# A change to a kernel

A Trainium2 kernel in Tile. Each change is traced through the code before it is run; then its result is given, and at the end why.

## The inputs

From the reference program:

~~~python
kernel_name = 'mk_decoder_postln_d2_seqx_r4_9e67c5'
~~~

The reference program's inputs, by name, type and shape:

~~~text
x: float32 [16, 128, 256]
ctx_1024: float32 [16, 128, 256]
fside_BxSxS2_0: float32 [16, 128, 128]
mask_SxS2_ik0: int32 [128, 128]
L0_attn_gate_norm_w: float32 [256]
L0_attn_gate_w: float32 [8, 256]
L0_attn_shared_gate_w: float32 [1024, 256]
L0_attn_shared_down_w: float32 [256, 512]
L0_attn_expert_gate_w: float32 [8, 1024, 256]
L0_attn_expert_down_w: float32 [8, 256, 512]
L0_xattn_Wq: float32 [256, 256]
L0_xattn_bq: float32 [256]
L0_xattn_Wk: float32 [256, 256]
L0_xattn_bk: float32 [256]
L0_xattn_Wv: float32 [256, 256]
L0_xattn_bv: float32 [256]
L0_xattn_Wo: float32 [256, 256]
L0_xattn_bo: float32 [256]
L0_xattn_distance_scaling: float32 []
L0_ffn_kernel: float32 [256, 256]
L0_ffn_bias: float32 [256]
L0_ffn_a: float32 [256, 16]
L0_ffn_b: float32 [16, 256]
L1_attn_norm_w: float32 [256]
L1_attn_in_proj_w: float32 [256, 1288]
L1_attn_conv_w: float32 [768, 4]
L1_attn_conv_b: float32 [768]
L1_attn_dt_bias: float32 [8]
L1_attn_A_log: float32 [8]
L1_attn_D: float32 [8]
L1_attn_ssm_norm_w: float32 [512]
L1_attn_out_proj_w: float32 [512, 256]
L1_attn_scorer_w1: float32 [256, 64]
L1_attn_scorer_w2: float32 [64, 1]
L1_attn_summ_w: float32 [256, 64]
L1_attn_q_w: float32 [256, 64]
L1_attn_k_w: float32 [64, 64]
L1_attn_v_w: float32 [64, 256]
L1_attn_gate_w: float32 [512, 256]
L1_xattn_W_q: float32 [256, 1024]
L1_xattn_W_k: float32 [256, 1024]
L1_xattn_W_v: float32 [256, 1024]
L1_xattn_W_o: float32 [1024, 256]
L1_ffn_gate_w: float32 [8, 256]
L1_ffn_w_gate: float32 [8, 1024, 256]
L1_ffn_w_up: float32 [8, 1024, 256]
L1_ffn_w_down: float32 [8, 256, 1024]
~~~

## The kernel

This version passes the check below. Parts that the changes do not touch are left out, as marked.

~~~python
from contextlib import ExitStack
from types import SimpleNamespace
import concourse.bass as bass
import concourse.tile as tile
from concourse import mybir
from concourse.masks import make_identity
F32 = mybir.dt.float32
F16 = mybir.dt.float16
BF16 = mybir.dt.bfloat16
I32 = mybir.dt.int32
U32 = mybir.dt.uint32
AF = mybir.ActivationFunctionType
ALU = mybir.AluOpType
AX = mybir.AxisListType
PSUM = bass.MemoryType.PSUM
DRAM = bass.MemoryType.DRAM
P = 128
NB = 16
D = 256
KD = D // P
MAGIC = 12582912.0
class Kernel:
    def __init__(self, tc, ins, ctx):
        self.tc, self.nc, self.ins = tc, tc.nc, ins
        nc = self.nc
        self.const = ctx.enter_context(tc.tile_pool(name="const", bufs=1))
        self.x = [self.new(self.const, [P, D], F32, f"x{b}") for b in range(NB)]
        self.ident = self.new(self.const, [P, P], F32, "ident")
        make_identity(nc, self.ident)
        self.identb = self.new(self.const, [P, P], BF16, "identb")
        nc.vector.tensor_copy(self.identb, self.ident)
        self.ones = self.new(self.const, [P, P], F32, "ones")
        nc.vector.memset(self.ones, 1.0)
        self.upper = self.new(self.const, [P, P], F32, "upper")
        nc.gpsimd.affine_select(
            out=self.upper, in_=self.ones, compare_op=ALU.is_ge, fill=0.0, base=0,
            pattern=[[1, P]], channel_multiplier=-1,
        )
        self.lower = self.new(self.const, [P, P], F32, "lower")
        nc.gpsimd.affine_select(
            out=self.lower, in_=self.ones, compare_op=ALU.is_gt, fill=0.0, base=0,
            pattern=[[-1, P]], channel_multiplier=1,
        )
        self.mhalf = self.new(self.const, [P, 16], F32, "mhalf")
        nc.gpsimd.memset(self.mhalf, -0.5)
        self.iota = self.new(self.const, [P, 64], F32, "iota")
        nc.gpsimd.iota(
            self.iota, pattern=[[1, 64]], base=0, channel_multiplier=0,
            allow_small_or_imprecise_dtypes=True,
        )
    def new(self, pool, shape, dtype, tag, bufs=None):
        return pool.tile(shape, dtype, name=tag, tag=tag, bufs=bufs)
    def load(self, pool, name, shape, src=None, rearr=None, **kw):
        t = self.new(pool, shape, F32, name)
        src = self.ins[name] if src is None else src
        self.nc.sync.dma_start(t, src.rearrange(rearr, **kw) if rearr else src)
        return t
    def rows(self, pool, name, n):
        t = self.new(pool, [P, n], F32, name)
        self.nc.sync.dma_start(t, self.ins[name].partition_broadcast(P))
        return t
    def rsqrt(self, pool, out, sums, scale, eps, tag):
        n = out.shape[-1]
        t = self.new(pool, [P, n], F32, tag)[: out.shape[0]]
        self.nc.gpsimd.tensor_scalar(t, sums, scale, eps, ALU.mult, ALU.add)
        self.nc.gpsimd.tensor_tensor(out, t, self.mhalf[: out.shape[0], :n], ALU.pow)
    def layernorm(self, pool, out, r):
        nc = self.nc
        st = self.new(pool, [P, 6], F32, "ln_st")
        nc.vector.bn_stats(st, r)
        mv = self.new(pool, [P, 2], F32, "ln_mv")
        nc.vector.bn_aggr(mv, st)
        rs = self.new(pool, [P, 1], F32, "ln_rs")
        self.rsqrt(pool, rs, mv[:, 1:2], 1.0, 1e-5, "ln_t")
        nc.vector.tensor_scalar(out, r, mv[:, 0:1], rs, ALU.subtract, ALU.mult)
    def transposed(self, ps, dst, tiles, tag, scale=None):
        nc = self.nc
        for k in range(dst.shape[1]):
            pt = self.new(ps, [P, 512], F32, tag)
            for i, t in enumerate(tiles):
                nc.tensor.transpose(pt[:, i * P:(i + 1) * P], t[:, k * P:(k + 1) * P], self.ident)
            n = len(tiles) * P
            if scale is not None:
                nc.vector.tensor_scalar(dst[:, k, :], pt[:, :n], scale[:, k:k + 1], None, ALU.mult)
            else:
                nc.scalar.copy(dst[:, k, :], pt[:, :n])
NE = 8
CAP = 320
FF = 512
CHUNKS = [(0, 128), (128, 128), (256, 64)]
def stage0(K, ahead):
    tc, nc = K.tc, K.nc
    x = K.x
    with ExitStack() as ctx:
        wp = ctx.enter_context(tc.tile_pool(name="s0_w", bufs=2))
        keep = ctx.enter_context(tc.tile_pool(name="s0_keep", bufs=1))
        work = ctx.enter_context(tc.tile_pool(name="s0_work", bufs=2))
        small = ctx.enter_context(tc.tile_pool(name="s0_small", bufs=4))
        dram = ctx.enter_context(tc.tile_pool(name="s0_dram", bufs=1, space=DRAM))
        ps = ctx.enter_context(tc.tile_pool(name="s0_ps", bufs=2, space=PSUM))
        for b in range(NB):
            nc.sync.dma_start(x[b], K.ins["x"][b])
        y_dram = K.new(dram, [NE * CAP, D], F32, "y_dram")
        def weights(e):
            out = []
            for name, nk, n in (("gate", 2, 2 * FF), ("down", 4, D)):
                w = K.new(wp, [P, nk, n], F32, f"w_{name}")
                nc.sync.dma_start(w, K.ins[f"w_{name}"][e].rearrange("(k p) n -> p k n", p=P))
                wf = w.rearrange("p k n -> p (k n)")
                t = K.new(wp, [P, nk * n], F32, "w_t")
                acc = K.new(small, [P, 1], F32, f"w_acc_{name}")
                nc.scalar.activation(t, wf, AF.Abs, accum_out=acc)
                tot = K.new(ps, [P, 1], F32, "ps_s")
                nc.tensor.matmul(tot, K.ones, acc, start=True, stop=True)
                mean = K.new(small, [P, 1], F32, f"w_mean_{name}")
                nc.vector.tensor_scalar(mean, tot, 1.0 / (P * nk * n), 1e-5, ALU.mult, ALU.max)
                s = K.new(small, [P, 1], F32, f"w_s_{name}")
                nc.vector.reciprocal(s, mean)
                back = K.new(small, [P, 1], F32, f"w_back_{name}")
                nc.vector.tensor_scalar(back, mean, 1.0 / 127.0, None, ALU.mult)
                q = K.new(wp, [P, nk, n], BF16, f"q_{name}")
                qf = q.rearrange("p k n -> p (k n)")
                t = K.new(wp, [P, nk * n], F32, "w_t")
                nc.vector.tensor_scalar(t, wf, s, 1.0, ALU.mult, ALU.min)
                nc.gpsimd.tensor_scalar(t, t, -1.0, MAGIC, ALU.max, ALU.add)
                nc.vector.tensor_scalar(qf, t, MAGIC, None, ALU.subtract)
                out += [q, back]
            return out
        ss = K.new(keep, [P, NB], F32, "ss")
        am = K.new(keep, [P, NB], F32, "am")
        for b in range(NB):
            junk = K.new(work, [P, D], F32, "junk")
            nc.scalar.activation(junk, x[b], AF.Square, accum_out=ss[:, b:b + 1])
            nc.vector.tensor_reduce(am[:, b:b + 1], x[b], AX.X, ALU.max, apply_absolute_value=True)
        rs_bit = K.new(keep, [P, NB], F32, "rs_bit")
        K.rsqrt(small, rs_bit, ss, 1.0 / D, 1e-8, "rs_t")
        rs_gate = K.new(keep, [P, NB], F32, "rs_gate")
        K.rsqrt(small, rs_gate, ss, 1.0 / D, 1e-6, "rs_t")
        a = K.new(keep, [P, NB], F32, "a")
        nc.vector.tensor_tensor(a, am, rs_bit, ALU.mult)
        nc.vector.tensor_scalar(a, a, 1e-5, None, ALU.max)
        sc = K.new(keep, [P, NB], F32, "sc")
        nc.vector.reciprocal(sc, a)
        nc.vector.tensor_scalar(sc, sc, 127.0, None, ALU.mult)
        xq = K.new(keep, [P, NB, D], BF16, "xq")
        for b in range(NB):
            t = K.new(work, [P, D], F32, "xq_t")
            nc.vector.tensor_scalar(t, x[b], rs_bit[:, b:b + 1], sc[:, b:b + 1], ALU.mult, ALU.mult)
            nc.vector.tensor_scalar(xq[:, b, :], t, MAGIC, MAGIC, ALU.add, ALU.subtract)
        a3 = K.new(keep, [P, NB, 3], BF16, "a3")
        rest = a
        for i in range(3):
            nc.vector.tensor_copy(a3[:, :, i], rest)
            if i < 2:
                r = K.new(small, [P, NB], F32, "a_rest")
                nc.vector.tensor_tensor(r, rest, a3[:, :, i], ALU.subtract)
                rest = r
        xT = K.new(work, [P, KD, NB * P], F32, "xT", bufs=1)
        nc.scalar.dma_start(xT, K.ins["xT"].rearrange("(k p) n -> p k n", p=P))
        gw = K.load(keep, "gate_wT", [P, KD, NE], rearr="(k p) e -> p k e", p=P)
        gn = K.load(keep, "gate_norm_w", [P, KD], rearr="(k p) -> p k", p=P)
        for k in range(KD):
            nc.vector.tensor_scalar(gw[:, k, :], gw[:, k, :], gn[:, k:k + 1], None, ALU.mult)
        lg_ps = K.new(ps, [P, NB, NE], F32, "ps_s")
        for b in range(NB):
            for k in range(KD):
                nc.tensor.matmul(
                    lg_ps[:, b, :], xT[:, k, b * P:(b + 1) * P], gw[:, k, :],
                    start=(k == 0), stop=(k == KD - 1),
                )
        W3 = [P, NB, NE]
        def over(v):
            return v.unsqueeze(2).to_broadcast(W3)
        pr = K.new(keep, W3, F32, "pr")
        nc.vector.tensor_tensor(pr, lg_ps, over(rs_gate), ALU.mult)
        softmax8(K, small, pr)
        W4 = [P, NB, NE, NE]
        before = K.new(keep, [P, NE, NE], F32, "before")
        nc.gpsimd.affine_select(
            out=before, in_=K.ones[:, :NE * NE].rearrange("p (e j) -> p e j", j=NE),
            compare_op=ALU.is_gt, fill=0.0, base=0, pattern=[[1, NE], [-1, NE]], channel_multiplier=0,
        )
        me, other = pr.unsqueeze(3).to_broadcast(W4), pr.unsqueeze(2).to_broadcast(W4)
        gt = K.new(work, W4, F32, "rank_gt", bufs=1)
        nc.vector.tensor_tensor(gt, other, me, ALU.is_gt)
        eq = K.new(work, W4, F32, "rank_eq", bufs=1)
        nc.vector.tensor_tensor(eq, other, me, ALU.is_equal)
        nc.vector.tensor_tensor(eq, eq, before.unsqueeze(1).to_broadcast(W4), ALU.mult)
        nc.vector.tensor_tensor(gt, gt, eq, ALU.add)
        rank = K.new(keep, W3, F32, "rank")
        nc.vector.tensor_reduce(rank, gt, AX.X, ALU.add)
        sel = K.new(keep, W3, F32, "sel")
        nc.vector.tensor_scalar(sel, pr, 0.0, None, ALU.is_gt)
        top = K.new(keep, W3, F32, "top")
        nc.vector.tensor_scalar(top, rank, 2.0, None, ALU.is_lt)
        nc.vector.tensor_tensor(sel, sel, top, ALU.mult)
        cum = K.new(ps, W3, F32, "ps_s")
        nc.tensor.matmul(cum, K.upper, sel, start=True, stop=False)
        for b in range(NB - 1):
            n = NB - 1 - b
            nc.tensor.matmul(
                cum[:, b + 1:, :], K.ones, sel[:, b, :].unsqueeze(1).to_broadcast([P, n, NE]),
                start=False, stop=(b == NB - 2),
            )
        pos = K.new(keep, W3, F32, "pos")
        nc.vector.tensor_copy(pos, cum)
        kept = K.new(keep, W3, F32, "kept")
        nc.vector.tensor_scalar(kept, pos, float(CAP), None, ALU.is_le)
        nc.vector.tensor_tensor(kept, kept, sel, ALU.mult)
        nc.vector.tensor_tensor(pos, pos, kept, ALU.mult)
        nc.vector.tensor_scalar(pos, pos, 1.0, None, ALU.subtract)
        wk = K.new(keep, W3, F32, "wk")
        nc.vector.tensor_tensor(wk, pr, kept, ALU.mult)
        eoff = K.new(keep, [P, NE], F32, "eoff")
        nc.gpsimd.iota(
            eoff, pattern=[[CAP, NE]], base=0, channel_multiplier=0,
            allow_small_or_imprecise_dtypes=True,
        )
        row = K.new(keep, W3, F32, "row")
        nc.vector.tensor_tensor(row, pos, eoff.unsqueeze(1).to_broadcast(W3), ALU.add)
        nc.vector.tensor_tensor(row, row, kept, ALU.mult)
        idx, wt = [], []
        for k in range(2):
            is_k = K.new(small, W3, F32, "is_k")
            nc.vector.tensor_scalar(is_k, rank, float(k), None, ALU.is_equal)
            t = K.new(small, W3, F32, "pick")
            nc.vector.tensor_tensor(t, is_k, row, ALU.mult)
            f = K.new(small, [P, NB], F32, "idx_f")
            nc.vector.tensor_reduce(f, t, AX.X, ALU.add)
            i = K.new(keep, [P, NB], U32, f"idx{k}")
            nc.vector.tensor_copy(i, f)
            t = K.new(small, W3, F32, "pick")
            nc.vector.tensor_tensor(t, is_k, wk, ALU.mult)
            w = K.new(keep, [P, NB], F32, f"wt{k}")
            nc.vector.tensor_reduce(w, t, AX.X, ALU.add)
            idx.append(i)
            wt.append(w)
        slots = K.new(keep, [P, CAP], F16, "slots")
        nc.gpsimd.iota(
            slots, pattern=[[1, CAP]], base=0, channel_multiplier=0,
            allow_small_or_imprecise_dtypes=True,
        )
        def mlp(xqT, a_col, n, w):
            qg, bg, qd, bd = w
            s1 = K.new(small, [P, 1], F32, "m_s1")[:n]
            nc.vector.tensor_scalar(s1, a_col, bg[:n], None, ALU.mult)
            pg = K.new(ps, [P, FF], F32, "ps_g")[:n]
            py = K.new(ps, [P, FF], F32, "ps_y")[:n]
            for k in range(KD):
                nc.tensor.matmul(pg, xqT[:, k, :], qg[:, k, :FF], start=(k == 0), stop=(k == KD - 1))
            for k in range(KD):
                nc.tensor.matmul(py, xqT[:, k, :], qg[:, k, FF:], start=(k == 0), stop=(k == KD - 1))
            sg = K.new(work, [P, FF], F32, "m_sg")[:n]
            nc.scalar.activation(sg, pg, AF.Silu, scale=s1)
            h = K.new(work, [P, FF], F32, "m_h")[:n]
            nc.vector.scalar_tensor_tensor(h, py, s1, sg, ALU.mult, ALU.mult)
            ss = K.new(small, [P, 1], F32, "m_ss")[:n]
            nc.scalar.activation(sg, h, AF.Square, accum_out=ss)
            am = K.new(small, [P, 1], F32, "m_am")[:n]
            nc.vector.tensor_reduce(am, h, AX.X, ALU.max, apply_absolute_value=True)
            rs = K.new(small, [P, 1], F32, "m_rs")[:n]
            K.rsqrt(small, rs, ss, 1.0 / FF, 1e-8, "m_rt")
            a2 = K.new(small, [P, 1], F32, "m_a2")[:n]
            nc.vector.tensor_scalar(a2, am, rs, 1e-5, ALU.mult, ALU.max)
            s2 = K.new(small, [P, 1], F32, "m_s2")[:n]
            nc.vector.reciprocal(s2, a2)
            nc.vector.tensor_scalar(s2, s2, 127.0, None, ALU.mult)
            s3 = K.new(small, [P, 1], F32, "m_s3")[:n]
            nc.vector.tensor_scalar(s3, a2, bd[:n], None, ALU.mult)
            nc.vector.tensor_scalar(h, h, rs, s2, ALU.mult, ALU.mult)
            hq = K.new(work, [P, FF], BF16, "m_hq")[:n]
            nc.vector.tensor_scalar(hq, h, MAGIC, MAGIC, ALU.add, ALU.subtract)
            pt = K.new(ps, [P, 4, P], BF16, "ps_t")
            for k in range(4):
                nc.tensor.transpose(pt[:, k, :n], hq[:, k * P:(k + 1) * P], K.identb[:n, :n])
            hT = K.new(work, [P, 4, P], BF16, "m_hT")
            nc.scalar.copy(hT[:, :, :n], pt[:, :, :n])
            po = K.new(ps, [P, D], F32, "ps_s")[:n]
            for k in range(4):
                nc.tensor.matmul(po, hT[:, k, :n], qd[:, k, :], start=(k == 0), stop=(k == 3))
            return po, s3
        w = weights(NE)
        ahead()
        for b in range(NB):
            pt = K.new(ps, [P, 4, P], BF16, "ps_t")
            for k in range(KD):
                nc.tensor.transpose(pt[:, k, :], xq[:, b, k * P:(k + 1) * P], K.identb)
            xqT = K.new(work, [P, KD, P], BF16, "xqT")
            nc.scalar.copy(xqT, pt[:, :KD, :])
            po, s = mlp(xqT, a[:, b:b + 1], P, w)
            nc.vector.scalar_tensor_tensor(x[b], po, s, x[b], ALU.mult, ALU.add)
        for e in range(NE):
            w = weights(e)
            hot = K.new(work, [P, NB, CAP], BF16, "hot")
            for b in range(NB):
                nc.vector.tensor_scalar(hot[:, b, :], slots, pos[:, b, e:e + 1], None, ALU.is_equal)
            xeT = K.new(work, [P, KD, CAP], BF16, "xeT")
            for k in range(KD):
                pg = K.new(ps, [P, FF], F32, "ps_g" if k else "ps_y")
                for b in range(NB):
                    nc.tensor.matmul(
                        pg[:, :CAP], xq[:, b, k * P:(k + 1) * P], hot[:, b, :],
                        start=(b == 0), stop=(b == NB - 1),
                    )
                nc.scalar.copy(xeT[:, k, :], pg[:, :CAP])
            for c0, n in CHUNKS:
                pa = K.new(ps, [P, 3], F32, "ps_s")[:n]
                for b in range(NB):
                    nc.tensor.matmul(
                        pa, hot[:, b, c0:c0 + n], a3[:, b, :], start=(b == 0), stop=(b == NB - 1),
                    )
                ae = K.new(small, [P, 1], F32, "ae")[:n]
                nc.vector.tensor_reduce(ae, pa, AX.X, ALU.add)
                po, s = mlp(xeT[:, :, c0:c0 + n], ae, n, w)
                y = K.new(work, [P, D], F32, "y")[:n]
                nc.scalar.mul(y, po, s)
                nc.sync.dma_start(y_dram[e * CAP + c0:e * CAP + c0 + n, :], y)
        for b in range(NB):
            for k in range(2):
                g = K.new(work, [P, D], F32, f"g{k}")
                nc.gpsimd.indirect_dma_start(
                    out=g[:], out_offset=None, in_=y_dram[:],
                    in_offset=bass.IndirectOffsetOnAxis(ap=idx[k][:, b:b + 1], axis=0),
                )
                nc.vector.scalar_tensor_tensor(x[b], g, wt[k][:, b:b + 1], x[b], ALU.mult, ALU.add)
            K.layernorm(small, x[b], x[b])
def softmax8(K, small, pr):
    nc = K.nc
    m = K.new(small, [P, NB], F32, "sm_m")
    nc.vector.tensor_reduce(m, pr, AX.X, ALU.max)
    nc.vector.tensor_tensor(pr, pr, m.unsqueeze(2).to_broadcast([P, NB, NE]), ALU.subtract)
    nc.scalar.activation(pr, pr, AF.Exp)
    s = K.new(small, [P, NB], F32, "sm_s")
    nc.vector.tensor_reduce(s, pr, AX.X, ALU.add)
    nc.vector.reciprocal(s, s)
    nc.vector.tensor_tensor(pr, pr, s.unsqueeze(2).to_broadcast([P, NB, NE]), ALU.mult)
NH = 16
HD = 16
def load1(K, pool):
    w = SimpleNamespace()
    w.q, w.k, w.v, w.o = (
        K.load(pool, n, [P, KD, D], rearr="(k p) n -> p k n", p=P)
        for n in ("l0x_WqT", "l0x_WkT", "l0x_WvT", "l0x_WoT")
    )
    w.bq, w.bk = (K.load(pool, n, [P, KD], rearr="(k p) -> p k", p=P) for n in ("l0x_bq", "l0x_bk"))
    w.bv, w.bo = (K.rows(pool, n, D) for n in ("l0x_bv", "l0x_bo"))
    w.dist = K.load(pool, "dist", [P, NB, P], rearr="b q k -> q b k")
    w.scale = K.rows(pool, "dist_scale", 1)
    return w
def stage1(K, w, ctxT):
    tc, nc = K.tc, K.nc
    x = K.x
    with ExitStack() as ctx:
        keep = ctx.enter_context(tc.tile_pool(name="s1_keep", bufs=1))
        grp = ctx.enter_context(tc.tile_pool(name="s1_grp", bufs=2))
        work = ctx.enter_context(tc.tile_pool(name="s1_work", bufs=2))
        small = ctx.enter_context(tc.tile_pool(name="s1_small", bufs=4))
        ps = ctx.enter_context(tc.tile_pool(name="s1_ps", bufs=2, space=PSUM))
        bias = w.dist
        tiny = K.new(keep, [P, 1], F32, "tiny")
        nc.vector.memset(tiny, 1e-9)
        nds = K.new(keep, [P, 1], F32, "nds")
        nc.vector.tensor_scalar(nds, w.scale, -1.0, None, ALU.mult)
        nc.vector.tensor_tensor(nds, nds, w.scale, ALU.min)
        for g in range(4):
            bg = bias[:, 4 * g:4 * g + 4, :]
            nc.scalar.activation(bg, bg, AF.Ln, bias=tiny)
            nc.gpsimd.tensor_scalar(bg, bg, nds, 1.0, ALU.mult, ALU.mult)
        pi = K.new(keep, [P, 1], I32, "pi")
        nc.gpsimd.iota(pi, pattern=[[0, 1]], base=0, channel_multiplier=1)
        nc.vector.tensor_scalar(pi, pi, 4, 1, ALU.logical_shift_right, ALU.bitwise_and)
        odd = K.new(keep, [P, 1], F32, "odd")
# ... lines 373 to 375 left out
        for g in range(4):
            cols = slice(g * 512, g * 512 + 512)
            xT = K.new(grp, [P, KD, 512], F32, "xT")
            K.transposed(ps, xT, x[4 * g:4 * g + 4], "ps_m")
            qT = K.new(grp, [P, KD, 512], F32, "qT")
            kT = [K.new(grp, [P, KD, 512], F32, f"kT{j}") for j in range(2)]
# ... lines 382 to 391 left out
            for b in range(4 * g, 4 * g + 4):
# ... lines 393 to 433 left out
                K.layernorm(small, x[b], r)
def attend(K, small, ps, s, scale):
    nc = K.nc
    m = K.new(small, [P, NH], F32, "at_m")
    for i in range(2):
        mine = slice(8 * i, 8 * i + 8)
# ... lines 440 to 445 left out
        pt = K.new(ps, [P, 4, P], F32, "ps_t")
# ... lines 447 to 452 left out
def load2(K, pool):
    w = SimpleNamespace()
    w.kernel = K.load(pool, "l0f_kernel", [P, KD, D], rearr="(k p) n -> p k n", p=P)
    w.aT = K.load(pool, "l0f_aT", [16, D])
    w.b = K.load(pool, "l0f_b", [16, D])
    w.bias = K.rows(pool, "l0f_bias", D)
    return w
def stage2(K, wts):
    tc, nc = K.tc, K.nc
    x = K.x
    with ExitStack() as ctx:
        work = ctx.enter_context(tc.tile_pool(name="s2_work", bufs=3))
        small = ctx.enter_context(tc.tile_pool(name="s2_small", bufs=4))
        ps = ctx.enter_context(tc.tile_pool(name="s2_ps", bufs=2, space=PSUM))
        w = wts.kernel
        am = K.new(small, [P, 1], F32, "am")
        nc.vector.tensor_reduce(am, w, AX.XY, ALU.max, apply_absolute_value=True)
# ... lines 470 to 475 left out
        scale = K.new(small, [P, 1], F32, "scale")
# ... lines 477 to 479 left out
        wf = w.rearrange("p k n -> p (k n)")
# ... lines 481 to 497 left out
SH = 8
SP = 64
DI = SH * SP
NST = 128
CONV = DI + 2 * NST
CG = CONV // P
TAPS = 4
SLOTS = 50
SUM = 64
# ... lines 507 to 521 left out
    w.gate = K.load(pool, "l1a_gate_w", [P, 2 * KD, D], rearr="(k p) n -> p k n", p=P)
    return w
def stage3(K, w):
    tc, nc = K.tc, K.nc
    with ExitStack() as ctx:
        keep = ctx.enter_context(tc.tile_pool(name="s3_keep", bufs=1))
# ... lines 528 to 539 left out
def ssm(K, w, m):
    tc, nc = K.tc, K.nc
    x = K.x
    with ExitStack() as ctx:
        grp = ctx.enter_context(tc.tile_pool(name="s3_grp", bufs=2))
        work = ctx.enter_context(tc.tile_pool(name="s3_work", bufs=2))
        small = ctx.enter_context(tc.tile_pool(name="s3_small", bufs=2))
        ps = ctx.enter_context(tc.tile_pool(name="s3_ps", bufs=2, space=PSUM))
        ss = K.new(grp, [P, NB], F32, "ss", bufs=1)
# ... lines 549 to 551 left out
        rs = K.new(grp, [P, NB], F32, "rs", bufs=1)
        K.rsqrt(small, rs, ss, 1.0 / D, 1e-5, "rs_t")
        for g in range(4):
# ... lines 555 to 579 left out
            W = [P, 4, SH]
# ... lines 581 to 679 left out
def memory(K, w, m):
    tc, nc = K.tc, K.nc
    x = K.x
    with ExitStack() as ctx:
        one = ctx.enter_context(tc.tile_pool(name="s3m_one", bufs=1))
        work = ctx.enter_context(tc.tile_pool(name="s3m_work", bufs=2))
        small = ctx.enter_context(tc.tile_pool(name="s3m_small", bufs=4))
        dram = ctx.enter_context(tc.tile_pool(name="s3m_dram", bufs=1, space=DRAM))
        ps = ctx.enter_context(tc.tile_pool(name="s3m_ps", bufs=2, space=PSUM))
# ... lines 689 to 694 left out
        row = K.new(one, [P, NB, P], F32, "row")
# ... lines 696 to 722 left out
        nc.tensor.matmul(ptot, K.ones, sums, start=True, stop=True)
# ... lines 724 to 730 left out
        iota = K.iota[:, :SLOTS]
# ... lines 732 to 752 left out
        W = [P, NB, SLOTS]
# ... lines 754 to 801 left out
HK = 64
NC = NH * HK // P
AV = [(0, 6), (6, 5), (11, 5)]
def load4(K, pool):
    w = SimpleNamespace()
    w.q, w.k, w.v = (
        K.load(pool, n, [P, KD, NH * HK], rearr="(k p) n -> p k n", p=P)
        for n in ("l1x_W_q", "l1x_W_k", "l1x_W_v")
    )
    w.o = K.load(pool, "l1x_W_o", [P, NC, D], rearr="(k p) n -> p k n", p=P)
    w.mask = K.new(pool, [P, P], I32, "mask")
    K.nc.sync.dma_start(w.mask, K.ins["mask"])
    return w
def stage4(K, w, ctxT):
    tc, nc = K.tc, K.nc
    x = K.x
    with ExitStack() as ctx:
        keep = ctx.enter_context(tc.tile_pool(name="s4_keep", bufs=1))
        grp = ctx.enter_context(tc.tile_pool(name="s4_grp", bufs=2))
        work = ctx.enter_context(tc.tile_pool(name="s4_work", bufs=2))
        small = ctx.enter_context(tc.tile_pool(name="s4_small", bufs=4))
        ps = ctx.enter_context(tc.tile_pool(name="s4_ps", bufs=2, space=PSUM))
# ... lines 824 to 827 left out
        G = 2
# ... lines 829 to 897 left out
TOK = 32
FI = 1024
def load5(K, pool, e):
    w = SimpleNamespace()
    w.gate, w.up, w.down = (
        K.load(pool, n, [P, nk, m], src=K.ins[n][e], rearr="(k p) n -> p k n", p=P)
        for n, nk, m in (("l1f_gateT", KD, FI), ("l1f_upT", KD, FI), ("l1f_downT", FI // P, D))
    )
    return w
def stage5(K, wp, ready, out):
    tc, nc = K.tc, K.nc
    x = K.x
    with ExitStack() as ctx:
        keep = ctx.enter_context(tc.tile_pool(name="s5_keep", bufs=1))
        work = ctx.enter_context(tc.tile_pool(name="s5_work", bufs=2))
        small = ctx.enter_context(tc.tile_pool(name="s5_small", bufs=4))
        ps = ctx.enter_context(tc.tile_pool(name="s5_ps", bufs=2, space=PSUM))
        gw = K.load(keep, "l1f_gate_wT", [P, KD, NE], rearr="(k p) e -> p k e", p=P)
        pa = K.new(ps, [P, NB, NE], F32, "ps_y")
# ... lines 917 to 924 left out
        pt = K.new(ps, [P, P], F32, "ps_y")
# ... lines 926 to 928 left out
        for _ in range(TOK // 8):
# ... lines 930 to 932 left out
        sel = K.new(keep, [P, P], F32, "sel")
        nc.vector.tensor_scalar(sel, left, 0.0, None, ALU.is_lt)
        cum = K.new(keep, [P, P], F32, "cum")
# ... lines 936 to 938 left out
        pt = K.new(ps, [P, P], F32, "ps_y")
        nc.tensor.transpose(pt, cum, K.ident)
        pos = K.new(keep, [P, NB, NE], F32, "pos")
        nc.vector.tensor_copy(pos.rearrange("p b e -> p (b e)"), pt)
        W = [P, NE, 4, TOK]
        xin = K.new(keep, [P, KD, NE, NB * TOK], F32, "xin")
        back = K.new(keep, [P, 4, NE, P], F32, "back")
# ... lines 946 to 1008 left out
def decoder(tc, ins, out):
    with ExitStack() as ctx:
        K = Kernel(tc, ins, ctx)
        def pool(stack, name, **kw):
            return stack.enter_context(tc.tile_pool(name=name, **{"bufs": 1, **kw}))
# ... lines 1014 to 1018 left out
                def ahead():
                    w.ctxT = K.load(shared, "ctxT", [P, KD, NB * P], rearr="(k p) n -> p k n", p=P)
                    w.one, w.two = load1(K, p12), load2(K, p12)
# ... lines 1022 to 1036 left out
    def T(a):
        return np.ascontiguousarray(np.swapaxes(a, -1, -2))
# ... lines 1039 to 1072 left out
def kernel(**inputs):
# ... lines 1074 to 1077 left out
    ins = {
        n[len("in_"):-len("_dram")]: nc.dram_tensor(n, v.shape, mybir.dt.from_np(v.dtype), kind="ExternalInput").ap()
        for n, v in arrays.items()
    }
    out = nc.dram_tensor("out_0_dram", (NB, P, D), F32, kind="ExternalOutput").ap()
# ... lines 1083 to 1087 left out
~~~

## The check

Each version is built for the chip and then run in the instruction-level simulator with its race detector on. The run must end, and the outputs must be finite and agree with the reference within bounds. A version can fail by a data race, a semaphore race, a deadlock, NaN or inf, wrong values, a read of memory that it has not written, or a refusal by the build. The simulator fills memory that was never written with NaN and refuses most reads of bytes that still belong to an earlier tile. Tile gives a tile its slot at its first write; tiles of one tag take their slots in the order in which the code first writes them, while other ready work may be reordered; a deadlock over slots is found when the kernel is built. The race detector takes semaphore waits and drains, with what follows from them, as order. Queue order serves between TensorE's matmuls and transposes, except in the row-tile case below; on another engine it does not order a compute instruction's write after an earlier compute instruction's read, whatever the distance. It also counts as data races, when nothing orders them, two engines on one PSUM bank and 32-partition quadrant, reads included; two matmuls from different row tiles of one tiling mode into one bank and quadrant; and two Pool instructions in which different Q7 cores both read or both write the same 16 partitions, the cores being counted from each operand's start partition. A wait on an engine's compute instruction covers its earlier compute instructions. Most reads of SBUF or PSUM bytes last written under another tensor's name are refused, padding included.

## Change 1, to the kernel above

~~~diff
--- before.py
+++ after.py
@@ -87,7 +87,8 @@
 NE = 8
 CAP = 320
 FF = 512
-CHUNKS = [(0, 128), (128, 128), (256, 64)]
+PAIR = 2 * CAP
+QW = D + 8
 def stage0(K, ahead):
     tc, nc = K.tc, K.nc
     x = K.x
@@ -100,38 +101,45 @@
         ps = ctx.enter_context(tc.tile_pool(name="s0_ps", bufs=2, space=PSUM))
         for b in range(NB):
             nc.sync.dma_start(x[b], K.ins["x"][b])
-        y_dram = K.new(dram, [NE * CAP, D], F32, "y_dram")
+        magic = K.new(keep, [P, 1], F32, "magic")
+        nc.vector.memset(magic, MAGIC)
+        parts = K.new(keep, [P, 2], F32, "parts")
+        nc.vector.memset(parts[:, 0:1], 1.0 / (D * 2 * FF))
+        nc.vector.memset(parts[:, 1:2], 1.0 / (D * FF))
         def weights(e):
-            out = []
-            for name, nk, n in (("gate", 2, 2 * FF), ("down", 4, D)):
-                w = K.new(wp, [P, nk, n], F32, f"w_{name}")
-                nc.sync.dma_start(w, K.ins[f"w_{name}"][e].rearrange("(k p) n -> p k n", p=P))
-                wf = w.rearrange("p k n -> p (k n)")
-                t = K.new(wp, [P, nk * n], F32, "w_t")
-                acc = K.new(small, [P, 1], F32, f"w_acc_{name}")
-                nc.scalar.activation(t, wf, AF.Abs, accum_out=acc)
-                tot = K.new(ps, [P, 1], F32, "ps_s")
-                nc.tensor.matmul(tot, K.ones, acc, start=True, stop=True)
-                mean = K.new(small, [P, 1], F32, f"w_mean_{name}")
-                nc.vector.tensor_scalar(mean, tot, 1.0 / (P * nk * n), 1e-5, ALU.mult, ALU.max)
-                s = K.new(small, [P, 1], F32, f"w_s_{name}")
-                nc.vector.reciprocal(s, mean)
-                back = K.new(small, [P, 1], F32, f"w_back_{name}")
-                nc.vector.tensor_scalar(back, mean, 1.0 / 127.0, None, ALU.mult)
-                q = K.new(wp, [P, nk, n], BF16, f"q_{name}")
-                qf = q.rearrange("p k n -> p (k n)")
-                t = K.new(wp, [P, nk * n], F32, "w_t")
-                nc.vector.tensor_scalar(t, wf, s, 1.0, ALU.mult, ALU.min)
-                nc.gpsimd.tensor_scalar(t, t, -1.0, MAGIC, ALU.max, ALU.add)
-                nc.vector.tensor_scalar(qf, t, MAGIC, None, ALU.subtract)
-                out += [q, back]
-            return out
+            w = K.new(wp, [P, 3, 4 * D], F32, "w")
+            nc.sync.dma_start(w[:, :2, :], K.ins["w_gate"][e].rearrange("(k p) n -> p k n", p=P))
+            nc.sync.dma_start(
+                w[:, 2, :].rearrange("p (k n) -> p k n", n=D), K.ins["w_down"][e].rearrange("(k p) n -> p k n", p=P),
+            )
+            wf = w.rearrange("p k n -> p (k n)")
+            gate, down = slice(0, 2 * 4 * D), slice(2 * 4 * D, 3 * 4 * D)
+            acc = K.new(small, [P, 2], F32, "w_acc")
+            q = K.new(wp, [P, 3, 4 * D], BF16, "q", bufs=5)
+            qf = q.rearrange("p k n -> p (k n)")
+            nc.scalar.activation(qf[:, gate], wf[:, gate], AF.Abs, accum_out=acc[:, 0:1])
+            nc.vector.tensor_reduce(acc[:, 1:2], wf[:, down], AX.X, ALU.add, apply_absolute_value=True)
+            tot = K.new(ps, [P, 2], F32, "ps_o")
+            nc.tensor.matmul(tot, K.ones, acc, start=True, stop=True)
+            mean = K.new(small, [P, 2], F32, "w_mean")
+            nc.vector.tensor_tensor(mean, tot, parts, ALU.mult)
+            nc.vector.tensor_scalar(mean, mean, 1e-5, None, ALU.max)
+            s = K.new(small, [P, 2], F32, "w_s")
+            nc.vector.reciprocal(s, mean)
+            back = K.new(small, [P, 2], F32, "w_back", bufs=10)
+            nc.vector.tensor_scalar(back, mean, 1.0 / 127.0, None, ALU.mult)
+            nc.scalar.activation(wf[:, gate], wf[:, gate], AF.Identity, scale=s[:, 0:1], bias=magic)
+            nc.scalar.activation(wf[:, down], wf[:, down], AF.Identity, scale=s[:, 1:2], bias=magic)
+            nc.vector.tensor_scalar(qf, wf, MAGIC, 1.0, ALU.subtract, ALU.min)
+            nc.vector.tensor_scalar(qf, qf, -1.0, None, ALU.max)
+            return q, q[:, 2, :].rearrange("p (k n) -> p k n", n=D), back
         ss = K.new(keep, [P, NB], F32, "ss")
         am = K.new(keep, [P, NB], F32, "am")
         for b in range(NB):
             junk = K.new(work, [P, D], F32, "junk")
             nc.scalar.activation(junk, x[b], AF.Square, accum_out=ss[:, b:b + 1])
             nc.vector.tensor_reduce(am[:, b:b + 1], x[b], AX.X, ALU.max, apply_absolute_value=True)
+        shared = weights(NE)
         rs_bit = K.new(keep, [P, NB], F32, "rs_bit")
         K.rsqrt(small, rs_bit, ss, 1.0 / D, 1e-8, "rs_t")
         rs_gate = K.new(keep, [P, NB], F32, "rs_gate")
@@ -142,30 +150,25 @@
         sc = K.new(keep, [P, NB], F32, "sc")
         nc.vector.reciprocal(sc, a)
         nc.vector.tensor_scalar(sc, sc, 127.0, None, ALU.mult)
-        xq = K.new(keep, [P, NB, D], BF16, "xq")
+        xq = K.new(keep, [P, NB, QW], BF16, "xq")
+        nc.vector.memset(xq[:, :, D:], 0.0)
         for b in range(NB):
             t = K.new(work, [P, D], F32, "xq_t")
             nc.vector.tensor_scalar(t, x[b], rs_bit[:, b:b + 1], sc[:, b:b + 1], ALU.mult, ALU.mult)
-            nc.vector.tensor_scalar(xq[:, b, :], t, MAGIC, MAGIC, ALU.add, ALU.subtract)
-        a3 = K.new(keep, [P, NB, 3], BF16, "a3")
-        rest = a
-        for i in range(3):
-            nc.vector.tensor_copy(a3[:, :, i], rest)
-            if i < 2:
-                r = K.new(small, [P, NB], F32, "a_rest")
-                nc.vector.tensor_tensor(r, rest, a3[:, :, i], ALU.subtract)
-                rest = r
-        xT = K.new(work, [P, KD, NB * P], F32, "xT", bufs=1)
-        nc.scalar.dma_start(xT, K.ins["xT"].rearrange("(k p) n -> p k n", p=P))
+            nc.vector.tensor_scalar(xq[:, b, :D], t, MAGIC, MAGIC, ALU.add, ALU.subtract)
+        nc.vector.tensor_copy(xq[:, :, D:D + 2].bitcast(F32), a.unsqueeze(2))
         gw = K.load(keep, "gate_wT", [P, KD, NE], rearr="(k p) e -> p k e", p=P)
         gn = K.load(keep, "gate_norm_w", [P, KD], rearr="(k p) -> p k", p=P)
         for k in range(KD):
             nc.vector.tensor_scalar(gw[:, k, :], gw[:, k, :], gn[:, k:k + 1], None, ALU.mult)
-        lg_ps = K.new(ps, [P, NB, NE], F32, "ps_s")
+        lg_ps = K.new(ps, [P, NB, NE], F32, "ps_o")
         for b in range(NB):
+            if b % 4 == 0:
+                xT = K.new(work, [P, KD, 4 * P], F32, "xT")
+                nc.scalar.dma_start(xT, K.ins["xT"].rearrange("(k p) n -> p k n", p=P)[:, :, b * P:(b + 4) * P])
             for k in range(KD):
                 nc.tensor.matmul(
-                    lg_ps[:, b, :], xT[:, k, b * P:(b + 1) * P], gw[:, k, :],
+                    lg_ps[:, b, :], xT[:, k, b % 4 * P:(b % 4 + 1) * P], gw[:, k, :],
                     start=(k == 0), stop=(k == KD - 1),
                 )
         W3 = [P, NB, NE]
@@ -181,9 +184,11 @@
             compare_op=ALU.is_gt, fill=0.0, base=0, pattern=[[1, NE], [-1, NE]], channel_multiplier=0,
         )
         me, other = pr.unsqueeze(3).to_broadcast(W4), pr.unsqueeze(2).to_broadcast(W4)
-        gt = K.new(work, W4, F32, "rank_gt", bufs=1)
+        gt, eq = (
+            K.new(work, [P, 5, FF], F32, "m_h")[:, :2, :].rearrange("p a (b e j) -> p (a b) e j", e=NE, j=NE)
+            for _ in range(2)
+        )
         nc.vector.tensor_tensor(gt, other, me, ALU.is_gt)
-        eq = K.new(work, W4, F32, "rank_eq", bufs=1)
         nc.vector.tensor_tensor(eq, other, me, ALU.is_equal)
         nc.vector.tensor_tensor(eq, eq, before.unsqueeze(1).to_broadcast(W4), ALU.mult)
         nc.vector.tensor_tensor(gt, gt, eq, ALU.add)
@@ -194,31 +199,51 @@
         top = K.new(keep, W3, F32, "top")
         nc.vector.tensor_scalar(top, rank, 2.0, None, ALU.is_lt)
         nc.vector.tensor_tensor(sel, sel, top, ALU.mult)
-        cum = K.new(ps, W3, F32, "ps_s")
-        nc.tensor.matmul(cum, K.upper, sel, start=True, stop=False)
-        for b in range(NB - 1):
-            n = NB - 1 - b
-            nc.tensor.matmul(
-                cum[:, b + 1:, :], K.ones, sel[:, b, :].unsqueeze(1).to_broadcast([P, n, NE]),
-                start=False, stop=(b == NB - 2),
-            )
+        first = K.new(keep, [P, NE, NB], F32, "first")
+        nc.vector.memset(first, 1.0)
+        nc.vector.memset(first[:, :, 0:1], 0.0)
+        sel_e = sel.rearrange("p b e -> p e b")
+        sofar = K.new(keep, [P, NE, NB], F32, "sofar")
+        nc.vector.tensor_copy(sofar, sel_e)
+        run = K.new(keep, [P, NE, NB], F32, "run")
+        nc.vector.tensor_tensor_scan(
+            run.rearrange("p e b -> p (e b)"), first.rearrange("p e b -> p (e b)"),
+            sofar.rearrange("p e b -> p (e b)"), 0.0, ALU.mult, ALU.add,
+        )
+        nc.vector.tensor_tensor(run, run, sofar, ALU.subtract)
+        cum = K.new(ps, [P, NE, NB], F32, "ps_o")
+        nc.tensor.matmul(cum, K.upper, sofar, start=True, stop=False)
+        nc.tensor.matmul(cum, K.ones, run, start=False, stop=True)
         pos = K.new(keep, W3, F32, "pos")
-        nc.vector.tensor_copy(pos, cum)
+        nc.vector.tensor_copy(pos, cum.rearrange("p e b -> p b e"))
         kept = K.new(keep, W3, F32, "kept")
         nc.vector.tensor_scalar(kept, pos, float(CAP), None, ALU.is_le)
         nc.vector.tensor_tensor(kept, kept, sel, ALU.mult)
-        nc.vector.tensor_tensor(pos, pos, kept, ALU.mult)
-        nc.vector.tensor_scalar(pos, pos, 1.0, None, ALU.subtract)
         wk = K.new(keep, W3, F32, "wk")
         nc.vector.tensor_tensor(wk, pr, kept, ALU.mult)
-        eoff = K.new(keep, [P, NE], F32, "eoff")
+        at = K.new(keep, [P, NE], F32, "at")
+        jump = K.new(keep, [P, NE], F32, "jump")
+        for e in range(NE):
+            nc.vector.memset(at[:, e:e + 1], float(PAIR * (e // 2) + 2 * P * (e % 2) - 1))
+            nc.vector.memset(jump[:, e:e + 1], float(64 if e % 2 else 2 * P))
+        row = K.new(keep, W3, F32, "row")
+        nc.vector.tensor_scalar(row, pos, 2.0 * P, None, ALU.is_gt)
+        nc.vector.tensor_tensor(row, row, jump.unsqueeze(1).to_broadcast(W3), ALU.mult)
+        nc.vector.tensor_tensor(row, row, pos, ALU.add)
+        nc.vector.tensor_tensor(row, row, at.unsqueeze(1).to_broadcast(W3), ALU.add)
+        nc.vector.tensor_tensor(row, row, kept, ALU.mult)
+        away = K.new(keep, [P, NB], F32, "away")
         nc.gpsimd.iota(
-            eoff, pattern=[[CAP, NE]], base=0, channel_multiplier=0,
-            allow_small_or_imprecise_dtypes=True,
+            away, pattern=[[P, NB]], base=NE * CAP, channel_multiplier=1, allow_small_or_imprecise_dtypes=True,
         )
-        row = K.new(keep, W3, F32, "row")
-        nc.vector.tensor_tensor(row, pos, eoff.unsqueeze(1).to_broadcast(W3), ALU.add)
-        nc.vector.tensor_tensor(row, row, kept, ALU.mult)
+        xs = [K.new(dram, [NE * CAP + NB * P, QW], BF16, "xs_dram")]
+        y_dram = K.new(dram, [NE * CAP, D], F32, "y_dram")
+        zero = K.new(keep, [P, QW], BF16, "zero")
+        nc.vector.memset(zero, 0.0)
+        n = NE * CAP // P
+        nc.sync.dma_start(
+            xs[0][:NE * CAP, :].rearrange("(t p) c -> p t c", p=P), zero.unsqueeze(1).to_broadcast([P, n, QW]),
+        )
         idx, wt = [], []
         for k in range(2):
             is_k = K.new(small, W3, F32, "is_k")
@@ -235,89 +260,124 @@
             nc.vector.tensor_reduce(w, t, AX.X, ALU.add)
             idx.append(i)
             wt.append(w)
-        slots = K.new(keep, [P, CAP], F16, "slots")
-        nc.gpsimd.iota(
-            slots, pattern=[[1, CAP]], base=0, channel_multiplier=0,
-            allow_small_or_imprecise_dtypes=True,
-        )
-        def mlp(xqT, a_col, n, w):
-            qg, bg, qd, bd = w
-            s1 = K.new(small, [P, 1], F32, "m_s1")[:n]
-            nc.vector.tensor_scalar(s1, a_col, bg[:n], None, ALU.mult)
-            pg = K.new(ps, [P, FF], F32, "ps_g")[:n]
-            py = K.new(ps, [P, FF], F32, "ps_y")[:n]
-            for k in range(KD):
-                nc.tensor.matmul(pg, xqT[:, k, :], qg[:, k, :FF], start=(k == 0), stop=(k == KD - 1))
-            for k in range(KD):
-                nc.tensor.matmul(py, xqT[:, k, :], qg[:, k, FF:], start=(k == 0), stop=(k == KD - 1))
-            sg = K.new(work, [P, FF], F32, "m_sg")[:n]
-            nc.scalar.activation(sg, pg, AF.Silu, scale=s1)
-            h = K.new(work, [P, FF], F32, "m_h")[:n]
-            nc.vector.scalar_tensor_tensor(h, py, s1, sg, ALU.mult, ALU.mult)
-            ss = K.new(small, [P, 1], F32, "m_ss")[:n]
-            nc.scalar.activation(sg, h, AF.Square, accum_out=ss)
-            am = K.new(small, [P, 1], F32, "m_am")[:n]
-            nc.vector.tensor_reduce(am, h, AX.X, ALU.max, apply_absolute_value=True)
-            rs = K.new(small, [P, 1], F32, "m_rs")[:n]
-            K.rsqrt(small, rs, ss, 1.0 / FF, 1e-8, "m_rt")
-            a2 = K.new(small, [P, 1], F32, "m_a2")[:n]
-            nc.vector.tensor_scalar(a2, am, rs, 1e-5, ALU.mult, ALU.max)
-            s2 = K.new(small, [P, 1], F32, "m_s2")[:n]
-            nc.vector.reciprocal(s2, a2)
-            nc.vector.tensor_scalar(s2, s2, 127.0, None, ALU.mult)
-            s3 = K.new(small, [P, 1], F32, "m_s3")[:n]
-            nc.vector.tensor_scalar(s3, a2, bd[:n], None, ALU.mult)
-            nc.vector.tensor_scalar(h, h, rs, s2, ALU.mult, ALU.mult)
-            hq = K.new(work, [P, FF], BF16, "m_hq")[:n]
-            nc.vector.tensor_scalar(hq, h, MAGIC, MAGIC, ALU.add, ALU.subtract)
-            pt = K.new(ps, [P, 4, P], BF16, "ps_t")
-            for k in range(4):
-                nc.tensor.transpose(pt[:, k, :n], hq[:, k * P:(k + 1) * P], K.identb[:n, :n])
-            hT = K.new(work, [P, 4, P], BF16, "m_hT")
-            nc.scalar.copy(hT[:, :, :n], pt[:, :, :n])
-            po = K.new(ps, [P, D], F32, "ps_s")[:n]
-            for k in range(4):
-                nc.tensor.matmul(po, hT[:, k, :n], qd[:, k, :], start=(k == 0), stop=(k == 3))
-            return po, s3
-        w = weights(NE)
+            g = K.new(small, [P, NB], F32, "to_f")
+            nc.vector.scalar_tensor_tensor(g, w, 0.0, away, ALU.is_equal, ALU.mult)
+            nc.vector.tensor_tensor(g, g, f, ALU.add)
+            to = K.new(keep, [P, NB], U32, f"to{k}")
+            nc.vector.tensor_copy(to, g)
+            for b in range(NB):
+                nc.gpsimd.indirect_dma_start(
+                    out=xs[0][:], out_offset=bass.IndirectOffsetOnAxis(ap=to[:, b:b + 1], axis=0),
+                    in_=xq[:, b, :], in_offset=None,
+                )
+        def mlp(tiles, rows, factor, bg, bd, done):
+            T = len(tiles)
+            xqT = K.new(work, [P, 10, P], BF16, "xqT")
+            for t0 in range(0, T, 4):
+                n = min(4, T - t0)
+                pt = K.new(ps, [P, 8, P], BF16, "ps_t")
+                for t in range(n):
+                    for k in range(KD):
+                        nc.tensor.transpose(pt[:, 2 * t + k, :], rows(t0 + t)[:, k * P:(k + 1) * P], K.identb)
+                nc.scalar.copy(xqT[:, 2 * t0:2 * (t0 + n), :], pt[:, :2 * n, :])
+            s1 = K.new(small, [P, T], F32, "m_s1")
+            nc.vector.tensor_tensor(s1, factor, bg, ALU.mult)
+            h = K.new(work, [P, 5, FF], F32, "m_h")
+            ss = K.new(small, [P, 5], F32, "m_ss")
+            am = K.new(small, [P, 5], F32, "m_am")
+            for t in range(T):
+                pg = K.new(ps, [P, FF], F32, "ps_g")
+                py = K.new(ps, [P, FF], F32, "ps_y")
+                for j, dst in enumerate((pg, py)):
+                    for part, w in tiles[t]:
+                        for k in range(KD):
+                            nc.tensor.matmul(
+                                dst[part, :], xqT[:, 2 * t + k, part], w[0][:, k, FF * j:FF * j + FF],
+                                start=(k == 0), stop=(k == KD - 1),
+                            )
+                sg = K.new(work, [P, FF], F32, "m_sg", bufs=3)
+                nc.scalar.activation(sg, pg, AF.Silu, scale=s1[:, t:t + 1])
+                nc.vector.scalar_tensor_tensor(h[:, t, :], py, s1[:, t:t + 1], sg, ALU.mult, ALU.mult)
+                nc.scalar.activation(sg, h[:, t, :], AF.Square, accum_out=ss[:, t:t + 1])
+                nc.vector.tensor_reduce(am[:, t:t + 1], h[:, t, :], AX.X, ALU.max, apply_absolute_value=True)
+            rs = K.new(small, [P, 5], F32, "m_rs")
+            K.rsqrt(small, rs[:, :T], ss[:, :T], 1.0 / FF, 1e-8, "m_rt")
+            a2 = K.new(small, [P, 5], F32, "m_a2")
+            nc.vector.tensor_tensor(a2[:, :T], am[:, :T], rs[:, :T], ALU.mult)
+            nc.vector.tensor_scalar(a2[:, :T], a2[:, :T], 1e-5, None, ALU.max)
+            s2 = K.new(small, [P, 5], F32, "m_s2")
+            nc.vector.reciprocal(s2[:, :T], a2[:, :T])
+            nc.vector.scalar_tensor_tensor(s2[:, :T], rs[:, :T], 127.0, s2[:, :T], ALU.mult, ALU.mult)
+            s3 = K.new(small, [P, 5], F32, "m_s3")
+            nc.vector.tensor_tensor(s3[:, :T], a2[:, :T], bd, ALU.mult)
+            for t in range(T):
+                if t % 2:
+                    nc.scalar.activation(h[:, t, :], h[:, t, :], AF.Identity, scale=s2[:, t:t + 1], bias=magic)
+                else:
+                    nc.vector.tensor_scalar(h[:, t, :], h[:, t, :], s2[:, t:t + 1], MAGIC, ALU.mult, ALU.add)
+                pt = K.new(ps, [P, 4, P], F32, "ps_t")
+                for k in range(4):
+                    nc.tensor.transpose(pt[:, k, :], h[:, t, k * P:(k + 1) * P], K.ident)
+                hT = K.new(work, [P, 4, P], BF16, "m_hT", bufs=3)
+                if t % 2:
+                    nc.vector.tensor_scalar(hT, pt, MAGIC, None, ALU.subtract)
+                else:
+                    nc.scalar.activation(hT, pt, AF.Identity, bias=unmagic)
+                po = K.new(ps, [P, D], F32, "ps_o")
+                for part, w in tiles[t]:
+                    for k in range(4):
+                        nc.tensor.matmul(po[part, :], hT[:, k, part], w[1][:, k, :], start=(k == 0), stop=(k == 3))
+                done(t, po, s3[:, t:t + 1])
+        unmagic = K.new(keep, [P, 1], F32, "unmagic")
+        nc.vector.memset(unmagic, -MAGIC)
+        every = slice(0, P)
         ahead()
-        for b in range(NB):
-            pt = K.new(ps, [P, 4, P], BF16, "ps_t")
-            for k in range(KD):
-                nc.tensor.transpose(pt[:, k, :], xq[:, b, k * P:(k + 1) * P], K.identb)
-            xqT = K.new(work, [P, KD, P], BF16, "xqT")
-            nc.scalar.copy(xqT, pt[:, :KD, :])
-            po, s = mlp(xqT, a[:, b:b + 1], P, w)
-            nc.vector.scalar_tensor_tensor(x[b], po, s, x[b], ALU.mult, ALU.add)
-        for e in range(NE):
-            w = weights(e)
-            hot = K.new(work, [P, NB, CAP], BF16, "hot")
-            for b in range(NB):
-                nc.vector.tensor_scalar(hot[:, b, :], slots, pos[:, b, e:e + 1], None, ALU.is_equal)
-            xeT = K.new(work, [P, KD, CAP], BF16, "xeT")
-            for k in range(KD):
-                pg = K.new(ps, [P, FF], F32, "ps_g" if k else "ps_y")
-                for b in range(NB):
-                    nc.tensor.matmul(
-                        pg[:, :CAP], xq[:, b, k * P:(k + 1) * P], hot[:, b, :],
-                        start=(b == 0), stop=(b == NB - 1),
-                    )
-                nc.scalar.copy(xeT[:, k, :], pg[:, :CAP])
-            for c0, n in CHUNKS:
-                pa = K.new(ps, [P, 3], F32, "ps_s")[:n]
-                for b in range(NB):
-                    nc.tensor.matmul(
-                        pa, hot[:, b, c0:c0 + n], a3[:, b, :], start=(b == 0), stop=(b == NB - 1),
-                    )
-                ae = K.new(small, [P, 1], F32, "ae")[:n]
-                nc.vector.tensor_reduce(ae, pa, AX.X, ALU.add)
-                po, s = mlp(xeT[:, :, c0:c0 + n], ae, n, w)
-                y = K.new(work, [P, D], F32, "y")[:n]
-                nc.scalar.mul(y, po, s)
-                nc.sync.dma_start(y_dram[e * CAP + c0:e * CAP + c0 + n, :], y)
+        ready = {}
+        def shared4(g):
+            def add(t, po, s):
+                b = 4 * g + t
+                nc.vector.scalar_tensor_tensor(x[b], po, s, x[b], ALU.mult, ALU.add)
+            ab = a[:, 4 * g:4 * g + 4]
+            mlp(
+                [[(every, shared)]] * 4, lambda t: xq[:, 4 * g + t, :], ab,
+                shared[2][:, 0:1].to_broadcast([P, 4]), shared[2][:, 1:2].to_broadcast([P, 4]), add,
+            )
+        def routed2(j):
+            mine = slice(PAIR * j, PAIR * j + PAIR)
+            xe = K.new(work, [P, 5, QW], BF16, "xe")
+            nc.sync.dma_start(xe, xs[0][mine, :].rearrange("(t p) c -> p t c", p=P))
+            w0, w1 = ready.pop(2 * j), ready.pop(2 * j + 1)
+            backs = []
+            for i in range(2):
+                t = K.new(small, [P, 5], F32, f"m_b{i}")
+                nc.vector.tensor_copy(t[:, 0:2], w0[2][:, i:i + 1].to_broadcast([P, 2]))
+                nc.vector.tensor_copy(t[:, 2:4], w1[2][:, i:i + 1].to_broadcast([P, 2]))
+                nc.vector.tensor_copy(t[:64, 4:5], w0[2][:64, i:i + 1])
+                nc.vector.tensor_copy(t[64:, 4:5], w1[2][64:, i:i + 1])
+                backs.append(t)
+            y = K.new(work, [P, 5, D], F32, "y")
+            def put(t, po, s):
+                if t % 2:
+                    nc.vector.tensor_scalar(y[:, t, :], po, s, None, ALU.mult)
+                else:
+                    nc.scalar.mul(y[:, t, :], po, s)
+            mlp(
+                [[(every, w0)]] * 2 + [[(every, w1)]] * 2 + [[(slice(0, 64), w0), (slice(64, P), w1)]],
+                lambda t: xe[:, t, :], xe[:, :, D:D + 2].bitcast(F32).rearrange("p t c -> p (t c)"), *backs, put,
+            )
+            nc.sync.dma_start(y_dram[mine, :].rearrange("(t p) c -> p t c", p=P), y)
+        for g in range(4):
+            shared4(g)
+            if g % 2:
+                ready[g // 2] = weights(g // 2)
+        for j in range(NE // 2):
+            for e in (2 * j + 2, 2 * j + 3):
+                if e < NE:
+                    ready[e] = weights(e)
+            routed2(j)
         for b in range(NB):
             for k in range(2):
-                g = K.new(work, [P, D], F32, f"g{k}")
+                g = K.new(work, [P, D], F32, f"g{k}", bufs=4)
                 nc.gpsimd.indirect_dma_start(
                     out=g[:], out_offset=None, in_=y_dram[:],
                     in_offset=bass.IndirectOffsetOnAxis(ap=idx[k][:, b:b + 1], axis=0),
~~~

### Trace

1. Hunks in order.
 - Constants: CHUNKS goes; PAIR=640 and QW=264 come.
 - `weights`: one `w` (2 slots), `q` (5), `w_back` (10), bank tag `ps_o`, new `magic` and `parts`.
 - `shared = weights(NE)` moves up.
 - `xq` widens to QW with `a` stored as fp32 bits; `a3` goes; `xT` comes in four parts.
 - `gt`/`eq` use tag `m_h`.
 - `cum` uses a scan and two matmuls; `row` gets a new layout; `xs_dram` is zeroed and scattered into.
 - `mlp` is batched over up to 5 tiles, with split outputs in the last; a new schedule follows, and `g0`/`g1` get 4 slots.

2. Weights. `w[:, :2, :]` and `w[:, 2, :]` fill all 3×1024 columns. `acc` column 0 comes from ScalarE and column 1 from VectorE, both before `matmul(tot, K.ones, acc)`. The divisors are 256·1024 and 256·512, the old `P*nk*n`. `tensor_tensor(mean, tot, parts)` has one PSUM input. The ScalarE result `w*s+MAGIC` rounds to an integer, then MAGIC is subtracted and the result clamped to [-1,1]. Clamping after rounding gives the same set as before. The bf16 dump in `qf[:, gate]` is overwritten through the same tile, while the accumulator output is fp32. The values agree.

3. Does the slot count for `q` deadlock? First writes run: shared, 0, 1, 2, 3 (five slots), then `routed2(0)`. Weights 4 takes shared's slot, last read in `shared4(3)`. Weights 5 takes slot 0's, last read in `routed2(0)`, which is written earlier. For j=2, 6 and 7 take the slots of 1 and 2, used in pairs 0 and 1. j=3 loads nothing. `w_back` has 10 slots for 9 uses. `ready` holds 0 (g=1) and 1 (g=3) before `pop`. No cycle arises.

4. PSUM. The tags are `ps_o`, `ps_t`, `ps_g`, `ps_y`, with 2 slots each: 8 banks. `[P,8,P]` bf16 and `[P,4,P]` fp32 are both 2048 bytes, one bank. `ps_s` has no remaining user in this pool. It fits exactly.

5. Ranks. `m_h[:, :2, :]` has 1024 columns = 16·8·8, and (a b) has strides 512 and 64 with b=8, so it merges. `gt` and `eq` take both slots; the first `h` comes later and waits for their release. Each `h[:, t, :]` is written before it is read.

6. Positions. `first` is 0 at b=0 of each expert and 1 elsewhere, so the scan restarts every 16 columns; subtracting `sofar` gives an exclusive sum over blocks. `K.upper` gives the inclusive sum in a block. The group has start=True and then start=False over the same columns, which accumulates. The result matches the old count.
 Rows for e=0: pos 1 → 0, pos 256 → 255, pos 257 → 257+256-1 = 512, pos 320 → 575. For e=1: pos 1 → 256, pos 256 → 511, pos 257 → 257+64+255 = 576, pos 320 → 639. For e=7: the base is 1920+256-1, the last row 2559. Tile 4 of each pair has expert 2j on partitions 0-63 and 2j+1 on 64-127, as `mlp` splits it.

7. Scatter. Dropped picks have `w == 0`, f=0, and go to 2560+128b+p, at most 4607, the last row of `xs_dram`. A kept pick has pr>0, so it stays on its row. Indices within one DMA are unique, which the Trainium skill's DMA page requires. Could the k=0 and k=1 DMAs, or the zero fill, race on rows? Every scatter names `xs[0][:]` as output, so the overlap with the fill and with each other is tracked, as is the read in `routed2`. Slots with no token read zeros from the fill.

8. The widened `xq`. Columns D to D+8 are zeroed, then D:D+2 hold fp32 `a`. Byte offset 512 and row pitch 528 are both multiples of 4, so the bitcast is aligned. Is a bf16 view of half an fp32 harmful? A low half may look like a NaN in bf16. Only DMAs with equal dtypes move those bytes; the transposes read columns 0-255. The reads go through `.bitcast(F32)`, so no arithmetic sees the pattern. A simulator that inspects values in a copy could object; the code does not settle this, and it remains a small risk. The `rearrange("p t c -> p (t c)")` has c=1 with t stride 132 words; the merge is representable as one stride, though a strict helper might refuse it.

9. `mlp`. With T=5: t0=0 fills `xqT` 0-7, t0=4 fills 8-9. With T=4, 0-7 only, and only those are read. For t=4 the outputs go to `dst[0:64]` and `dst[64:128]`, with `lhsT` of 64 columns and K=128: two column tiles over the same row groups, start partitions 0 and 64, both legal. Does the second start=True clear the first group's bits? The Trainium skill's PSUM page limits the clearing to the written quadrants: 0-1 against 2-3. The second group therefore leaves the first intact, and TensorE order covers the shared bank. `po` splits likewise.

10. Quantising. With `s2 = rs*127/a2`, `h*s2+MAGIC` rounds to an integer. The fp32 transpose against `K.ident` moves MAGIC+n, and the later `-MAGIC` gives n, at most 127 in size, exact in bf16. This relies on fp32 transposes being exact, as a move or as a sum with zeros. Both outputs of the `-MAGIC` alternation are equal. For empty rows s1=0, h=0, a2=1e-5, so everything stays finite. `magic` and `unmagic` are written before use. `ss`, `am` are read only in `:T`.

11. Backs. `m_b` columns 0:2, 2:4, and both halves of column 4 are written before the products. Rows of `y_dram`: 4 pairs × 640 = 2560, all written before the gathers, which name `y_dram[:]`. Dropped picks gather row 0 with weight 0, a finite value.

12. Space, in bytes per partition: const 19008, keep about 15970, wp 55296, work about 70850, small about 7900: about 169000. `ahead` adds ctxT 16384, load1 about 18530 and load2 5120: about 209050, against about 212800. The same count for the old version is about 205570, so growth is near 3500. It fits by about 3800, unless the omitted lines of decoder hold another pool; those cannot be judged.

13. `xT` in parts: b=0,4,8,12 load 512 columns, and `b % 4 * P` indexes inside them. The two slots rotate behind the matmuls of the part before last, with no cycle.

14. Weighing. No certain fault was met. The riskiest access is the read of `xs_dram` after 32 scatters, closed by `out=xs[0][:]` covering the whole tile together with the prior zero fill. Residual risks are the narrow space margin, the size-1 merge after the bitcast, and the fp32 bits under a bf16 name. The forecast is a pass.

Verdict before the run: it passes the check (chance of passing: 76 in 100).

### Result

The version produced NaN or inf.

~~~text
NonfiniteError: xq_219 has 1 nan elements, 0.002959280303030303%
~~~

## Trying a fix

Step 8 named it as a risk. One element in 0.002959…% makes 33792 = 128·264: a bf16 scatter source `xq[:, b, :]`, where half of `a`'s fp32 bits reads as NaN. The rows must travel as fp32 words, in the scatter and in the `xe` load.

~~~diff
--- before.py
+++ after.py
@@ -237,11 +237,11 @@
             away, pattern=[[P, NB]], base=NE * CAP, channel_multiplier=1, allow_small_or_imprecise_dtypes=True,
         )
-        xs = [K.new(dram, [NE * CAP + NB * P, QW], BF16, "xs_dram")]
+        xs = [K.new(dram, [NE * CAP + NB * P, QW // 2], F32, "xs_dram")]
         y_dram = K.new(dram, [NE * CAP, D], F32, "y_dram")
-        zero = K.new(keep, [P, QW], BF16, "zero")
+        zero = K.new(keep, [P, QW // 2], F32, "zero")
         nc.vector.memset(zero, 0.0)
         n = NE * CAP // P
         nc.sync.dma_start(
-            xs[0][:NE * CAP, :].rearrange("(t p) c -> p t c", p=P), zero.unsqueeze(1).to_broadcast([P, n, QW]),
+            xs[0][:NE * CAP, :].rearrange("(t p) c -> p t c", p=P), zero.unsqueeze(1).to_broadcast([P, n, QW // 2]),
         )
         idx, wt = [], []
@@ -269,5 +269,5 @@
                 nc.gpsimd.indirect_dma_start(
                     out=xs[0][:], out_offset=bass.IndirectOffsetOnAxis(ap=to[:, b:b + 1], axis=0),
-                    in_=xq[:, b, :], in_offset=None,
+                    in_=xq[:, b, :].bitcast(F32), in_offset=None,
                 )
         def mlp(tiles, rows, factor, bg, bd, done):
@@ -346,5 +346,5 @@
             mine = slice(PAIR * j, PAIR * j + PAIR)
             xe = K.new(work, [P, 5, QW], BF16, "xe")
-            nc.sync.dma_start(xe, xs[0][mine, :].rearrange("(t p) c -> p t c", p=P))
+            nc.sync.dma_start(xe[:, :, :].bitcast(F32), xs[0][mine, :].rearrange("(t p) c -> p t c", p=P))
             w0, w1 = ready.pop(2 * j), ready.pop(2 * j + 1)
             backs = []
~~~

Each fp32 word now holds either `a` itself, zeros, or two bf16 integers up to 127 in size, whose upper half keeps the exponent finite, so the finiteness check stays meaningful. Rows remain 528 bytes and the space is unchanged. The new risk is a subnormal word, where the upper integer is zero, if a copy flushed it. Everything after the scatters is also still unproven, so a hidden second fault is possible. A pass is likely. Chance of passing: 82 in 100.

The patched version passed the check.

The run confirms that the rows pass as fp32 words; no such word was NaN or inf. The same bytes move, so the patch only quiets the check (the patched version was not run on a chip). It gives up no overlap. "must travel as fp32 words" is too strong: three bf16 parts of `a`, as in the removed `a3`, should serve too if the reading side adds them up; that was not run. The `xe` hunk was not tested alone.

## Why change 1 failed

The check reads an operand as the type that the access names. In the patched scatter `xq` is still a bf16 tensor, but the access is `xq[:, b, :].bitcast(F32)`. A bf16 pattern is NaN when all its exponent bits are set and its fraction is not zero: 254 of 65,536 patterns. The low half of a finite fp32 can hold any of them. Before the change `a3` held converted bf16 values. By the Trainium skill's DMA page a copy casts only when the dtypes differ or the destination is float32r, so a chip would likely have moved the bytes unharmed.

The trace in hindsight. Step 8 met the fault and let it go as "a small risk". It even named a simulator that inspects values in a copy, and still weighed that low. The check lists NaN or inf as a failure, and the message shows that operands inside the kernel are scanned for it, not the outputs alone.

Its reason, "Only DMAs with equal dtypes move those bytes", is an argument about the chip and says nothing about that scan. The step also put no number on the risk. 16 blocks of 128 values, at 254 in 65,536 each, give about 8 NaN halves if the low bits are evenly spread, which makes at least one close to certain. Step 14 carried the low weight into the pass, and wrongly called the read of `xs_dram` the riskiest access; the scatter's source was.

The other doubt of step 8, the merge in `rearrange("p t c -> p (t c)")` with c of size 1, was unfounded: the patched version keeps that line and passes. The space margin of step 12 did not fail either, and the patch keeps the byte sizes of `xq`, `zero` and `xe`.

To carry over. When fp32 bits are packed into a bf16 tensor and a DMA operand spans them as bf16, count how many 16-bit halves can read as NaN or inf. This checker scans an operand under the type its access names, even where a chip only copies bytes; a `.bitcast(F32)` on both sides of the copy changes that type and moves the same bytes.
